# A change to a kernel

A Trainium2 kernel in raw Bass. Each change is traced through the code before it is run; then its result is given, and at the end why.

## The kernel

This version passes the check below. Lines that stand in the diff are not repeated here, as marked.

~~~python
import concourse.bass as bass
from concourse import mybir
from contextlib import ExitStack
B, L = 2048, 200
D_ID, D_CAT, D_USER = 64, 32, 32
D = D_ID + D_CAT
H1, H2 = 200, 80
BN_EPS = 1e-5
P = 128
SEQS = 2
GB = 16
QUARTERS = P // (SEQS * GB)
LQ = L // QUARTERS
SQ = SEQS * QUARTERS
GROUPS = B // GB
ROW = SEQS * L
TB = 4
BATCHES = [(a, min(TB, LQ - a)) for a in range(0, LQ, TB)]
# ... lines 19 to 26 stand in the diff
          emb_id, emb_cat, emb_user, att_w1, att_b1, att_w2, att_b2,
          fc1_w, fc1_b, bn1_g, bn1_b, bn1_m, bn1_v, fc2_w, fc2_b, bn2_g, bn2_b, bn2_m, bn2_v,
# ... lines 29 to 35 stand in the diff
            return ctx.enter_context(nc.sbuf_tensor(name, shape, dt))
        def pb(name, shape):
            return ctx.enter_context(nc.psum_tensor(name, shape, f32))
# ... lines 39 to 74 stand in the diff
        lane_w = sb("lane_w", [P, LQ])
# ... lines 76 to 84 stand in the diff
        fc3_bias = sb("fc3_bias", [P, 1])
        bn1 = sb("bn1", [H1C, 5, 2])
# ... lines 87 to 106 stand in the diff
        att_ready = sem("att_ready")
        candT_put = sem("candT_put")
        candT_taken = sem("candT_taken")
        tgt_put = sem("tgt_put")
        tgt_taken = sem("tgt_taken")
        idx_loaded = [sem(f"idx_loaded{u}") for u in range(2)]
        idx_step = sem("idx_step")
        idx_ready = sem("idx_ready")
        gathered = [[sem(f"gathered{u}_{j}") for j in range(NB)] for u in range(2)]
        tp_put = sem("tp_put")
        tp_taken = sem("tp_taken")
        w_row_ready = sem("w_row_ready")
        hid_put = sem("hid_put")
        hid_ready = sem("hid_ready")
        logit_add = sem("logit_add")
        logit_ready = sem("logit_ready")
        max_ready = sem("max_ready")
        exp_ready = sem("exp_ready")
        inv_ready = sem("inv_ready")
        prob_ready = sem("prob_ready")
        spread_put = sem("spread_put")
        lane_w_ready = sem("lane_w_ready")
        chunk_weighted = sem("chunk_weighted")
        chunk_pooled = sem("chunk_pooled")
        pooled_ready = sem("pooled_ready")
        pool_put = sem("pool_put")
        poolT_ready = sem("poolT_ready")
        bn_step = sem("bn_step")
        bn_sqrt = sem("bn_sqrt")
        bn_ready = sem("bn_ready")
        h1_put = sem("h1_put")
        h1_ready = sem("h1_ready")
        h2_put = sem("h2_put")
        h2_ready = sem("h2_ready")
        y_put = sem("y_put")
        fin_exp_in = sem("fin_exp_in")
        fin_exp = sem("fin_exp")
        fin_step = sem("fin_step")
        out_stored = sem("out_stored")
        block = ctx.enter_context(nc.Block())
        def groups(eng, body):
            body(0, 0, 0)
            body(1, 1, 0)
            with eng.Fori(1, GROUPS // 2) as t:
                body(2 * t, 0, t)
                body(2 * t + 1, 1, t)
            body(GROUPS, 0, GROUPS // 2)
        @block.sync
        def _(sp):
            def col(v):
                return v.rearrange("(n a) -> n a", a=1)
            sp.dma_start(idx_small[:, 0, :], cand_id.rearrange("(p c) -> p c", c=CH)).then_inc(small_loaded, 16)
# ... lines 159 to 176 stand in the diff
            sp.dma_start(fc3_bias[:, :], fc3_b.rearrange("(a n) -> a n", a=1).to_broadcast([P, 1])).then_inc(mlp_loaded, 16)
            sp.dma_start(score_s[:, :], score.rearrange("(p c) -> p c", c=CH)).then_inc(mlp_loaded, 16)
            for n, v in enumerate((fc1_b, bn1_g, bn1_b, bn1_m, bn1_v)):
                for c in range(2):
# ... lines 181 to 191 stand in the diff
        MLP_LOADS = 16 * (9 + 10 + 5)
        @block.gpsimd
        def _(pool):
            def gather(dst, table, at):
# ... lines 196 to 207 stand in the diff
                gather(cand_rows[:, c, D_ID:D], emb_cat, idx_fixed[:, 1, c:c + 1]).then_inc(small_gathered, 16)
                gather(user_rows[:, c, :], emb_user, idx_fixed[:, 2, c:c + 1]).then_inc(small_gathered, 16)
            def body(g, u, t):
                if isinstance(g, int) and g >= GROUPS:
# ... lines 212 to 217 stand in the diff
                    if chunks > need and not (isinstance(g, int) and g < 2):
                        pool.wait_ge(chunk_pooled, NC * (g - 2) + chunks)
# ... lines 220 to 230 stand in the diff
                k = c // TB
                if k >= 2:
                    pe.wait_ge(candT_taken, k - 1)
                for i in range(TB):
                    last = nc.tensor.transpose(tp[k % 2][0:D, i, :], cand_rows[:, c + i, :], ident[:, :])
                last.then_inc(candT_put, 1)
            for c in range(0, CH, TB):
                k = (CH + c) // TB
                pe.wait_ge(candT_taken, k - 1)
                for i in range(TB):
                    last = nc.tensor.transpose(tp[k % 2][0:D_USER, i, :], user_rows[:, c + i, :], ident[:, :])
                last.then_inc(candT_put, 1)
            pe.wait_ge(att_ready, 1)
            pe.wait_ge(candT_taken, CH // TB)
            for k in range(B // NT):
                if k >= 2:
                    pe.wait_ge(tgt_taken, k - 1)
                nc.tensor.matmul(hp[k % 2][0:D, :], w_tgt[:, :], candT[:, k * NT:(k + 1) * NT],
                                 start=True, stop=True).then_inc(tgt_put, 1)
            pe.wait_ge(candT_taken, 2 * CH // TB)
            pe.wait_ge(tgt_taken, B // NT)
            def body(g, u, t):
                first = isinstance(g, int) and g == 0
                last_one = isinstance(g, int) and g == GROUPS
                v = 1 - u
                if not first:
                    b = g - 1
                    pe.wait_ge(w_row_ready, b + 1)
                    pe.wait_ge(tp_taken, NB * (b + 1))
                    for i in range(GB + 1):
# ... lines 261 to 281 stand in the diff
                def gather_pooled():
# ... lines 283 to 297 stand in the diff
                            last = nc.tensor.transpose(tile[0:D, i, :], rows[u][:, a + i, :], ident[:, :])
                        last.then_inc(tp_put, 1)
                elif not first:
                    spread_weights()
                if not first:
                    gather_pooled()
            groups(pe, body)
            pe.wait_ge(mlp_loaded, MLP_LOADS)
            pe.wait_ge(poolT_ready, GROUPS)
            for k in range(B // NT):
                s = slice(k * NT, (k + 1) * NT)
                for c in range(2):
# ... lines 310 to 316 stand in the diff
                    last.then_inc(h1_put, 1)
                pe.wait_ge(h1_ready, 2 * (k + 1))
                if k:
                    pe.wait_ge(h2_ready, k)
                for c in range(2):
                    last = nc.tensor.matmul(lp[0:H2, :], fc2_s[:, c, :], h1T[:, c, :], start=(c == 0), stop=(c == 1))
                last.then_inc(h2_put, 1)
            pe.wait_ge(h2_ready, B // NT)
            for c in range(CH):
                last = nc.tensor.matmul(sp_m[:, c:c + 1], h2T[:, c::CH], fc3_s[:, :], start=True, stop=True)
            last.then_inc(y_put, 1)
        @block.scalar
        def _(act):
            for k in range(2 * CH // TB):
                act.wait_ge(candT_put, k + 1)
                w, dst = (D, candT) if k < CH // TB else (D_USER, userT)
                c = k * TB % CH
                act.activation(dst[:, :].rearrange("d (p c) -> d c p", c=CH)[:, c:c + TB, :],
                               tp[k % 2][0:w, :, :], ACT.Copy).then_inc(candT_taken, 1)
            act.wait_ge(att_loaded, 64)
            for k in range(B // NT):
                act.wait_ge(tgt_put, k + 1)
                act.activation(tgtT[:, k * NT:(k + 1) * NT], hp[k % 2][0:D, :], ACT.Identity,
                               bias=b1[:, :]).then_inc(tgt_taken, 1)
            act.wait_ge(tgt_taken, B // NT)
            def body(g, u, t):
                first = isinstance(g, int) and g == 0
                last_one = isinstance(g, int) and g == GROUPS
                b = g - 1
                if not first:
                    for i in range(GB):
                        act.wait_ge(hid_put, GB * b + i + 1)
                        if not (isinstance(b, int) and b == 0 and i < 2):
# ... lines 350 to 382 stand in the diff
            act.activation(bn1_w[:, 1, :], bn1_w[:, 0, :], ACT.Sqrt).then_inc(bn_sqrt, 1)
            act.activation(bn2_w[:, 1, :], bn2_w[:, 0, :], ACT.Sqrt).then_inc(bn_sqrt, 1)
            act.wait_ge(bn_ready, 1)
            for k in range(B // NT):
                for c in range(2):
                    act.wait_ge(h1_put, 2 * k + c + 1)
                    if k:
                        act.wait_ge(h2_put, k)
                    act.activation(h1T[:, c, :], hp[c][0:H1C, :], ACT.Relu, bias=bn1_w[:, 5, c:c + 1],
                                   scale=bn1_w[:, 3, c:c + 1]).then_inc(h1_ready, 1)
                act.wait_ge(h2_put, k + 1)
                act.activation(h2T[:, k * NT:(k + 1) * NT], lp[0:H2, :], ACT.Relu, bias=bn2_w[:, 5, :],
                               scale=bn2_w[:, 3, :]).then_inc(h2_ready, 1)
            act.wait_ge(fin_exp_in, 1)
            act.activation(fin[:, 1, :], fin[:, 0, :], ACT.Exp, scale=-1.0).then_inc(fin_exp, 1)
        @block.vector
        def _(dve):
            steps = [0]
            def link(ins, s=setup_step):
                steps[0] += 1
                ins.then_inc(s, 1)
                dve.wait_ge(s, steps[0])
            dve.wait_ge(small_loaded, 48)
            sizes = (N_ID, N_CAT, N_USER)
            for n, size in enumerate(sizes):
                last = nc.vector.tensor_scalar(idx_neg[:, n, :], idx_small[:, n, :], 0.0, float(size), ALU.is_lt, ALU.mult)
            link(last)
            link(nc.vector.tensor_tensor(idx_wrapped[:, :, :], idx_small[:, :, :], idx_neg[:, :, :], ALU.add))
            for n, size in enumerate(sizes):
# ... lines 412 to 437 stand in the diff
            nc.vector.tensor_tensor(w_tgt[:, :], w1_abcd[:, 1, :], w1_abcd[:, 2, :], ALU.subtract).then_inc(att_ready, 1)
            dve.wait_ge(att_ready, 1)
            dve.wait_ge(candT_taken, CH // TB)
            def body(g, u, t):
                first = isinstance(g, int) and g == 0
# ... lines 443 to 484 stand in the diff
                    nc.vector.tensor_reduce(pooled[:, :], partial[:, :, :].rearrange("p c d -> p d c"), AX,
                                            ALU.add).then_inc(pooled_ready, 1)
            body(0, 0, 0)
            body(1, 1, 0)
            with dve.Fori(1, GROUPS // 2 - 1) as t:
                body(2 * t, 0, t)
                body(2 * t + 1, 1, t)
            body(GROUPS - 2, 0, GROUPS // 2 - 1)
            body(GROUPS - 1, 1, GROUPS // 2 - 1)
            body(GROUPS, 0, GROUPS // 2)
            dve.wait_ge(mlp_loaded, MLP_LOADS)
            for src, w in ((bn1, bn1_w), (bn2, bn2_w)):
                last = nc.vector.tensor_scalar(w[:, 0, :], src[:, 4, :], BN_EPS, None, ALU.add)
            last.then_inc(bn_step, 1)
            dve.wait_ge(bn_sqrt, 2)
            steps[0] = 1
            for src, w in ((bn1, bn1_w), (bn2, bn2_w)):
                link(nc.vector.reciprocal(w[:, 2, :], w[:, 1, :]), bn_step)
                link(nc.vector.tensor_tensor(w[:, 3, :], w[:, 2, :], src[:, 1, :], ALU.mult), bn_step)
                link(nc.vector.tensor_tensor(w[:, 4, :], src[:, 0, :], src[:, 3, :], ALU.subtract), bn_step)
                link(nc.vector.tensor_tensor(w[:, 2, :], w[:, 4, :], w[:, 3, :], ALU.mult), bn_step)
                link(nc.vector.tensor_tensor(w[:, 5, :], w[:, 2, :], src[:, 2, :], ALU.add), bn_step)
            nc.vector.memset(fin[:, 7, :], 0.0).then_inc(bn_ready, 1)
            dve.wait_ge(bn_ready, 1)
            dve.wait_ge(y_put, 1)
            nc.vector.tensor_scalar(fin[:, 0, :], sp_m[:, 0:CH], fc3_bias[:, :], None, ALU.add).then_inc(fin_exp_in, 1)
            dve.wait_ge(fin_exp, 1)
            steps[0] = 0
            link(nc.vector.tensor_scalar(fin[:, 2, :], fin[:, 1, :], 1e-37, 1e37, ALU.max, ALU.min), fin_step)
            link(nc.vector.tensor_scalar(fin[:, 3, :], score_s[:, :], -1.0, 1.0, ALU.mult, ALU.add), fin_step)
            link(nc.vector.tensor_tensor(fin[:, 4, :], fin[:, 2, :], fin[:, 3, :], ALU.mult), fin_step)
            link(nc.vector.tensor_tensor(fin[:, 5, :], fin[:, 4, :], score_s[:, :], ALU.add), fin_step)
            link(nc.vector.reciprocal(fin[:, 6, :], fin[:, 5, :]), fin_step)
            nc.vector.tensor_tensor(fin[:, 7, :], fin[:, 6, :], score_s[:, :], ALU.mult).then_inc(fin_step, 1)
def kernel(**inputs):
    import numpy as np
    import concourse.bacc as bacc
    from concourse.bass_utils import run_bass_kernel_spmd
    def lanes(exp, ipv):
        x = np.stack([np.asarray(exp), np.asarray(ipv)]).reshape(SEQS, GROUPS, GB, QUARTERS, LQ)
        return x.transpose(1, 0, 3, 2, 4).reshape(GROUPS * P, LQ)
# ... lines 526 to 532 stand in the diff
        given[n] = inputs["L0_rec_" + n]
    arrays, args = {}, []
    for n, a in given.items():
        a = np.ascontiguousarray(a)
        arrays[f"in_{n}"] = a
        args.append(nc.dram_tensor(f"in_{n}", a.shape, mybir.dt.from_np(a.dtype), kind="ExternalInput").ap())
    args.append(nc.dram_tensor("out_0", (B, 1), mybir.dt.float32, kind="ExternalOutput").ap())
    build(nc, *args)
    r = run_bass_kernel_spmd(nc, [arrays], core_ids=[0])
    return r.results[0]["out_0"]
~~~

## The check

Each version is built for the chip and then run in the instruction-level simulator with its race detector on. The run must end, and the outputs must be finite and agree with the reference within bounds. A version can fail by a data race, a semaphore race, a deadlock, NaN or inf, wrong values, a read of memory that it has not written, or a refusal by the build. The simulator fills memory that was never written with NaN and refuses most reads of bytes that still belong to an earlier tile.

## Change 1, to the kernel above

~~~diff
--- before.py
+++ after.py
@@ -19,8 +19,17 @@
 NB = len(BATCHES)
 LC = 10
 NC = LQ // LC
+POOL_AFTER = {5: 0, 7: 1, 9: 2, 11: 3, 12: 4}
+PARTS = 3
+TBLOCK = 2
+OB = 3
+OBLOCKS = [BATCHES[m:m + TBLOCK] for m in range(0, NB, TBLOCK)]
+NO = len(OBLOCKS)
+AHEAD = 2
+LH = L // 2
+PIECES = 8
 CH = B // P
-EARLY = 4
+EARLY = 3
 H1C = H1 // 2
 NT = 512
 def build(nc, feat1, feat2, score, user_id, cand_id, cand_cat, seq_id, seq_cat,
@@ -29,7 +38,13 @@
           fc3_w, fc3_b, out):
     f32, i32 = mybir.dt.float32, mybir.dt.int32
     ALU, ACT, AX = mybir.AluOpType, mybir.ActivationFunctionType, mybir.AxisListType.X
+    bf16, f16 = mybir.dt.bfloat16, mybir.dt.float16
     N_ID, N_CAT, N_USER = emb_id.shape[0], emb_cat.shape[0], emb_user.shape[0]
+    CC = -(-N_CAT // P)
+    FULL = N_CAT // P
+    assert N_CAT <= 2048
+    PW = B * SQ * LQ // (PIECES * P)
+    cat_fixed = nc.dram_tensor("cat_fixed", (GROUPS, LQ * P), f16, kind="Internal").ap()
     ctx = ExitStack()
     with ctx:
         def sb(name, shape, dt=f32):
@@ -39,36 +54,48 @@
         def sem(name):
             return ctx.enter_context(nc.semaphore(name))
         ident = sb("ident", [P, P])
-        spread = sb("spread", [GB, SQ, P])
+        shift = sb("shift", [GB, 2 * P - GB])
         gather_lanes = sb("gather_lanes", [P, SEQS * GB])
         w1_abcd = sb("w1_abcd", [D, 4, D])
         w_seq = sb("w_seq", [D, D])
         w_tgt = sb("w_tgt", [D, D])
         b1 = sb("b1", [D, 1])
         w2 = sb("w2", [D, 1])
-        w2_cols = sb("w2_cols", [D, GB, GB])
         b2 = sb("b2", [GB, 1])
         idx_small = sb("idx_small", [P, 3, CH], i32)
         idx_neg = sb("idx_neg", [P, 3, CH])
         idx_wrapped = sb("idx_wrapped", [P, 3, CH])
         idx_fixed = sb("idx_fixed", [P, 3, CH], i32)
-        cand_rows = sb("cand_rows", [P, CH, D])
-        user_rows = sb("user_rows", [P, CH, D_USER])
         candT = sb("candT", [D, B])
         tgtT = sb("tgtT", [D, B])
-        userT = sb("userT", [D_USER, B])
-        poolT = sb("poolT", [D, SEQS, B])
-        idx_raw = [sb(f"idx_raw{u}", [P, 2, LQ], i32) for u in range(2)]
-        grp_neg = sb("grp_neg", [P, 2, LQ])
-        grp_wrapped = sb("grp_wrapped", [P, 2, LQ])
-        idx = [sb(f"idx{u}", [P, 2, LQ], i32) for u in range(2)]
+        smallT = sb("smallT", [D_USER + 2, B])
+        userT = smallT[0:D_USER, :]
+        late = sb("late", [P, SEQS * B])
+        poolT = late[0:D, :].rearrange("d (s b) -> d s b", s=SEQS)
+        assert 5 * PW <= SEQS * B
+        cat_raw = [late[:, n * PW:(n + 1) * PW].bitcast(i32) for n in range(2)]
+        cat_neg = late[:, 2 * PW:3 * PW]
+        cat_wrapped = late[:, 3 * PW:4 * PW]
+        cat_ok = [late[:, 4 * PW + n * PW // 2:4 * PW + (n + 1) * PW // 2].bitcast(f16) for n in range(2)]
+        table_row = sb("table_row", [P, CC])
+        table_row_i = sb("table_row_i", [P, CC], i32)
+        cat_parts = sb("cat_parts", [P, CC, PARTS, D_CAT], bf16)
+        cat_of = [sb(f"cat_of{u}", [P, LQ * P], f16) for u in range(2)]
+        onehot = [sb(f"onehot{n}", [P, CC, TBLOCK * TB * P], bf16) for n in range(OB)]
+        idx_raw = [sb(f"idx_raw{u}", [P, LQ], i32) for u in range(2)]
+        grp_neg = sb("grp_neg", [P, LQ])
+        grp_wrapped = sb("grp_wrapped", [P, LQ])
+        idx = [sb(f"idx{u}", [P, LQ], i32) for u in range(2)]
         rows = [sb(f"rows{u}", [P, LQ, D]) for u in range(2)]
-        seqT = [sb(f"seqT{u}", [D, GB, SQ, LQ]) for u in range(2)]
-        w_row = [sb(f"w_row{u}", [D, GB, D]) for u in range(2)]
+        cand_rows = rows[1][:, 0:CH, :]
+        user_rows = rows[1][:, CH:2 * CH, 0:D_USER]
+        cat_table = rows[1][:, 2 * CH:2 * CH + CC, 0:D_CAT]
+        cat_left = [rows[1][:, 2 * CH:2 * CH + CC, (1 + n) * D_CAT:(2 + n) * D_CAT] for n in range(2)]
+        seqT = sb("seqT", [D, GB, SQ, LQ])
+        w_row = sb("w_row", [D, GB, D])
         hid = [sb(f"hid{u}", [D, ROW]) for u in range(2)]
-        logit = sb("logit", [GB, SEQS, L])
         neg_max = sb("neg_max", [GB, SEQS])
-        expd = sb("expd", [GB, SEQS, L])
+        logitT = sb("logitT", [LH, ROW // LH * GB])
         exp_sum = sb("exp_sum", [GB, SEQS])
         inv_sum = sb("inv_sum", [GB, SEQS])
         prob = sb("prob", [GB, SEQS, L])
@@ -76,9 +103,7 @@
         weighted = sb("weighted", [P, LC, D])
         partial = sb("partial", [P, NC, D])
         pooled = sb("pooled", [P, D])
-        featT = sb("featT", [2, B])
-        fc1_f = sb("fc1_f", [2, H1])
-        fc1_u = sb("fc1_u", [D_USER, H1])
+        fc1_s = sb("fc1_s", [D_USER + 2, H1])
         fc1_x = sb("fc1_x", [D, 3, H1])
         fc2_s = sb("fc2_s", [H1C, 2, H2])
         fc3_s = sb("fc3_s", [H2, 1])
@@ -87,20 +112,35 @@
         bn2 = sb("bn2", [H2, 5, 1])
         bn1_w = sb("bn1_w", [H1C, 6, 2])
         bn2_w = sb("bn2_w", [H2, 6, 1])
-        h1T = sb("h1T", [H1C, 2, NT])
-        h2T = sb("h2T", [H2, B])
+        h1T = rows[0][0:H1C, :, :].rearrange("p l d -> p (l d)")[:, 0:2 * NT].rearrange("p (c n) -> p c n", c=2)
+        h2T = tgtT[0:H2, :]
         score_s = sb("score_s", [P, CH])
         fin = sb("fin", [P, 8, CH])
         tp = [pb(f"tp{u}", [P, TB, P]) for u in range(2)]
         hp = [pb(f"hp{u}", [P, 512]) for u in range(2)]
         lp = pb("lp", [P, 512])
-        sp_w = pb("sp_w", [P, 512])
-        sp_p = pb("sp_p", [P, 512])
-        sp_m = pb("sp_m", [P, 512])
+        cp = [pb(f"cp{u}", [P, 512]) for u in range(2)]
+        misc = pb("misc", [P, 512])
+        sp_w, sp_p, sp_m = misc[:, 0:LQ], misc[0:D, 64:64 + SEQS * GB], misc[:, 96:96 + CH]
+        lt = misc[0:LH, 128:128 + ROW // LH * GB]
         consts_made = sem("consts_made")
         att_loaded = sem("att_loaded")
         mlp_loaded = sem("mlp_loaded")
         small_loaded = sem("small_loaded")
+        cat_raw_loaded = [sem(f"cat_raw_loaded{n}") for n in range(2)]
+        cat_step = sem("cat_step")
+        cat_piece_ready = sem("cat_piece_ready")
+        cat_stored = [sem(f"cat_stored{n}") for n in range(PIECES)]
+        table_loaded = sem("table_loaded")
+        table_cleared = sem("table_cleared")
+        rows_numbered = sem("rows_numbered")
+        table_ready = sem("table_ready")
+        cat_spread = [sem(f"cat_spread{u}") for u in range(2)]
+        onehot_ready = sem("onehot_ready")
+        cat_put = sem("cat_put")
+        cat_taken = sem("cat_taken")
+        lt_taken = sem("lt_taken")
+        logits_put = sem("logits_put")
         small_fixed = sem("small_fixed")
         small_gathered = sem("small_gathered")
         setup_step = sem("setup_step")
@@ -159,18 +199,38 @@
             sp.dma_start(idx_small[:, 1, :], cand_cat.rearrange("(p c) -> p c", c=CH)).then_inc(small_loaded, 16)
             sp.dma_start(idx_small[:, 2, :], user_id.rearrange("(p c) -> p c", c=CH)).then_inc(small_loaded, 16)
             def load_idx(g, u):
-                sp.dma_start(idx_raw[u][:, 0, :], seq_id[bass.ds(g * P, P), :]).then_inc(idx_loaded[u], 16)
-                sp.dma_start(idx_raw[u][:, 1, :], seq_cat[bass.ds(g * P, P), :]).then_inc(idx_loaded[u], 16)
+                sp.dma_start(idx_raw[u][:, :], seq_id[bass.ds(g * P, P), :]).then_inc(idx_loaded[u], 16)
+            def spread_cat(g, u):
+                sp.dma_start(cat_of[u][:, :], cat_fixed[bass.ds(g, 1), :].to_broadcast([P, LQ * P])).then_inc(cat_spread[u], 16)
+            def load_piece(n):
+                if n >= 2:
+                    sp.wait_ge(cat_piece_ready, n - 1)
+                sp.dma_start(cat_raw[n % 2], seq_cat[n * P:(n + 1) * P, :]).then_inc(cat_raw_loaded[n % 2], 16)
+            def store_piece(n):
+                sp.wait_ge(cat_piece_ready, n + 1)
+                k = GROUPS // PIECES
+                sp.dma_start(cat_fixed[n * k:(n + 1) * k, :].rearrange("g (r c) -> (g r) c", c=PW),
+                             cat_ok[n % 2]).then_inc(cat_stored[n], 16)
+            load_piece(0)
             load_idx(0, 0)
+            load_piece(1)
             load_idx(1, 1)
+            sp.wait_ge(table_cleared, 1)
+            sp.dma_start(cat_table[:, 0:FULL, :], emb_cat[0:FULL * P, :].rearrange("(c p) d -> p c d", p=P)).then_inc(table_loaded, 16)
+            if N_CAT > FULL * P:
+                sp.dma_start(cat_table[0:N_CAT - FULL * P, FULL, :], emb_cat[FULL * P:, :]).then_inc(table_loaded, 16)
+            store_piece(0)
+            sp.wait_ge(cat_stored[0], 16)
+            spread_cat(0, 0)
+            spread_cat(1, 1)
             sp.dma_start(w1_abcd[:, :, :], att_w1.rearrange("(a p) n -> p a n", p=D)).then_inc(att_loaded, 16)
             sp.dma_start(b1[:, :], col(att_b1)).then_inc(att_loaded, 16)
             sp.dma_start(w2[:, :], att_w2).then_inc(att_loaded, 16)
             sp.dma_start(b2[:, :], att_b2.rearrange("(a n) -> a n", a=1).to_broadcast([GB, 1])).then_inc(att_loaded, 16)
-            sp.dma_start(featT[0:1, :], feat1.rearrange("(a n) -> a n", a=1)).then_inc(mlp_loaded, 16)
-            sp.dma_start(featT[1:2, :], feat2.rearrange("(a n) -> a n", a=1)).then_inc(mlp_loaded, 16)
-            sp.dma_start(fc1_f[:, :], fc1_w[0:2, :]).then_inc(mlp_loaded, 16)
-            sp.dma_start(fc1_u[:, :], fc1_w[2:2 + D_USER, :]).then_inc(mlp_loaded, 16)
+            sp.dma_start(smallT[D_USER:D_USER + 1, :], feat1.rearrange("(a n) -> a n", a=1)).then_inc(mlp_loaded, 16)
+            sp.dma_start(smallT[D_USER + 1:D_USER + 2, :], feat2.rearrange("(a n) -> a n", a=1)).then_inc(mlp_loaded, 16)
+            sp.dma_start(fc1_s[D_USER:D_USER + 2, :], fc1_w[0:2, :]).then_inc(mlp_loaded, 16)
+            sp.dma_start(fc1_s[0:D_USER, :], fc1_w[2:2 + D_USER, :]).then_inc(mlp_loaded, 16)
             sp.dma_start(fc1_x[:, :, :], fc1_w[2 + D_USER:, :].rearrange("(a p) n -> p a n", p=D)).then_inc(mlp_loaded, 16)
             sp.dma_start(fc2_s[:, :, :], fc2_w.rearrange("(a p) n -> p a n", p=H1C)).then_inc(mlp_loaded, 16)
             sp.dma_start(fc3_s[:, :], fc3_w).then_inc(mlp_loaded, 16)
@@ -181,11 +241,19 @@
                     sp.dma_start(bn1[:, n, c:c + 1], col(v)[c * H1C:(c + 1) * H1C, :]).then_inc(mlp_loaded, 16)
             for n, v in enumerate((fc2_b, bn2_g, bn2_b, bn2_m, bn2_v)):
                 sp.dma_start(bn2[:, n, :], col(v)).then_inc(mlp_loaded, 16)
+            for n in range(2, PIECES):
+                load_piece(n)
+                store_piece(n - 1)
+            store_piece(PIECES - 1)
+            for n in range(1, PIECES):
+                sp.wait_ge(cat_stored[n], 16)
             with sp.Fori(1, GROUPS // 2) as t:
                 for u in range(2):
                     g = 2 * t + u
                     sp.wait_ge(idx_ready, g - 1)
                     load_idx(g, u)
+                    sp.wait_ge(onehot_ready, NO * (g - 1))
+                    spread_cat(g, u)
             sp.wait_ge(fin_step, 6)
             sp.dma_start(out.rearrange("(p c) a -> p (c a)", c=CH), fin[:, 7, :]).then_inc(out_stored, 16)
             sp.wait_ge(out_stored, 16)
@@ -196,12 +264,13 @@
                 return pool.indirect_dma_start(out=dst, out_offset=None, in_=table,
                                                in_offset=bass.IndirectOffsetOnAxis(ap=at, axis=0))
             pool.memset(ident[:, :], 0.0).then_inc(consts_made, 1)
-            pool.memset(spread[:, :, :], 0.0).then_inc(consts_made, 1)
+            pool.memset(shift[:, :], 0.0).then_inc(consts_made, 1)
             pool.wait_ge(consts_made, 2)
             pool.affine_select(out=ident[:, :], in_=ident[:, :], compare_op=ALU.not_equal, fill=1.0, base=0,
                                pattern=[[-1, P]], channel_multiplier=1).then_inc(consts_made, 1)
-            pool.affine_select(out=spread[:, :, :], in_=spread[:, :, :], compare_op=ALU.not_equal, fill=1.0, base=0,
-                               pattern=[[-GB, SQ], [1, P]], channel_multiplier=-1).then_inc(consts_made, 1)
+            pool.affine_select(out=shift[:, :], in_=shift[:, :], compare_op=ALU.not_equal, fill=1.0, base=GB - P,
+                               pattern=[[1, 2 * P - GB]], channel_multiplier=-1).then_inc(consts_made, 1)
+            pool.iota(table_row_i[:, :], pattern=[[P, CC]], base=0, channel_multiplier=1).then_inc(rows_numbered, 1)
             pool.wait_ge(small_fixed, 1)
             for c in range(CH):
                 gather(cand_rows[:, c, 0:D_ID], emb_id, idx_fixed[:, 0, c:c + 1]).then_inc(small_gathered, 16)
@@ -212,6 +281,11 @@
                     return
                 pool.wait_ge(idx_ready, g + 1)
                 pool.nop(nofuse=True)
+                if isinstance(g, int) and g == 1:
+                    pool.wait_ge(candT_put, 2 * CH // TB)
+                    pool.nop(nofuse=True)
+                    pool.wait_ge(table_ready, 1)
+                    pool.nop(nofuse=True)
                 need = 0
                 for j, (a, n) in enumerate(BATCHES):
                     chunks = (a + n + LC - 1) // LC
@@ -220,11 +294,11 @@
                         pool.nop(nofuse=True)
                         need = chunks
                     for l in range(a, a + n):
-                        gather(rows[u][:, l, 0:D_ID], emb_id, idx[u][:, 0, l:l + 1]).then_inc(gathered[u][j], 16)
-                        gather(rows[u][:, l, D_ID:D], emb_cat, idx[u][:, 1, l:l + 1]).then_inc(gathered[u][j], 16)
+                        gather(rows[u][:, l, 0:D_ID], emb_id, idx[u][:, l:l + 1]).then_inc(gathered[u][j], 16)
             groups(pool, body)
         @block.tensor
         def _(pe):
+            pe.wait_ge(table_ready, 1)
             pe.wait_ge(consts_made, 4)
             pe.wait_ge(small_gathered, 16 * 3 * CH)
             for c in range(0, CH, TB):
@@ -261,21 +335,46 @@
                         if i < GB:
                             if not (isinstance(b, int) and b == 0 and i < 2):
                                 pe.wait_ge(hid_ready, GB * b + i - 1)
-                            nc.tensor.matmul(hp[i % 2][0:D, 0:ROW], w_row[v][:, i, :],
-                                             seqT[v][:, i, :, :].rearrange("d q l -> d (q l)"),
+                            nc.tensor.matmul(hp[i % 2][0:D, 0:ROW], w_row[:, i, :],
+                                             seqT[:, i, :, :].rearrange("d q l -> d (q l)"),
                                              start=True, stop=True).then_inc(hid_put, 1)
                         if i >= 1:
                             pe.wait_ge(hid_ready, GB * b + i)
                             if i == 1 and not (isinstance(b, int) and b == 0):
-                                pe.wait_ge(logit_ready, b)
-                            nc.tensor.matmul(lp[0:GB, 0:ROW], w2_cols[:, i - 1, :], hid[(i - 1) % 2][:, :],
-                                             start=(i == 1), stop=(i == GB)).then_inc(logit_add, 1)
+                                pe.wait_ge(lt_taken, b)
+                            for c in range(ROW // LH):
+                                last = nc.tensor.matmul(lt[:, c * GB + i - 1:c * GB + i],
+                                                        hid[(i - 1) % 2][:, c * LH:(c + 1) * LH], w2[:, :],
+                                                        start=True, stop=True)
+                            last.then_inc(logit_add, 1)
+                def turn_logits():
+                    pe.wait_ge(lt_taken, b + 1)
+                    if not (isinstance(b, int) and b == 0):
+                        pe.wait_ge(logit_ready, b)
+                    for c in range(ROW // LH):
+                        last = nc.tensor.transpose(lp[0:GB, c * LH:(c + 1) * LH], logitT[:, c * GB:(c + 1) * GB],
+                                                   ident[0:LH, 0:LH])
+                    last.then_inc(logits_put, 1)
+                def look_up(j):
+                    a, n = BATCHES[j]
+                    m = j // TBLOCK
+                    pe.wait_ge(onehot_ready, NO * g + m + 1)
+                    if not (isinstance(g, int) and g == 0 and j < 2):
+                        pe.wait_ge(cat_taken, NB * g + j - 1)
+                    for i in range(n):
+                        at = (a + i - OBLOCKS[m][0][0]) * P
+                        for c in range(CC):
+                            last = nc.tensor.matmul(cp[(u + j) % 2][:, i * PARTS * D_CAT:(i + 1) * PARTS * D_CAT],
+                                                    onehot[m % OB][:, c, at:at + P],
+                                                    cat_parts[:, c, :, :].rearrange("p k d -> p (k d)"),
+                                                    start=(c == 0), stop=(c == CC - 1))
+                    last.then_inc(cat_put, 1)
                 def spread_weights():
                     pe.wait_ge(prob_ready, b + 1)
                     if not (isinstance(b, int) and b == 0):
                         pe.wait_ge(lane_w_ready, b)
                     for q in range(SQ):
-                        last = nc.tensor.matmul(sp_w[:, 0:LQ], spread[:, q, :],
+                        last = nc.tensor.matmul(sp_w, shift[:, P - GB * (q + 1):2 * P - GB * (q + 1)],
                                                 prob[:, q // QUARTERS, (q % QUARTERS) * LQ:(q % QUARTERS + 1) * LQ],
                                                 start=(q == 0), stop=(q == SQ - 1))
                     last.then_inc(spread_put, 1)
@@ -283,15 +382,23 @@
                     pe.wait_ge(pooled_ready, b + 1)
                     if not (isinstance(b, int) and b == 0):
                         pe.wait_ge(poolT_ready, b)
-                    nc.tensor.matmul(sp_p[0:D, 0:SEQS * GB], pooled[:, :], gather_lanes[:, :],
+                    nc.tensor.matmul(sp_p, pooled[:, :], gather_lanes[:, :],
                                      start=True, stop=True).then_inc(pool_put, 1)
+                if not last_one:
+                    for j in range(AHEAD):
+                        look_up(j)
+                if not first:
+                    turn_logits()
                 if not last_one:
                     for j, (a, n) in enumerate(BATCHES):
                         if j == EARLY and not first:
                             spread_weights()
+                        if j + AHEAD < NB:
+                            look_up(j + AHEAD)
                         k = NB * g + j
                         tile = tp[(u + j) % 2]
-                        pe.wait_ge(gathered[u][j], 32 * n * (t + 1))
+                        pe.wait_ge(gathered[u][j], 16 * n * (t + 1))
+                        pe.wait_ge(cat_taken, k + 1)
                         if not (isinstance(g, int) and g == 0 and j < 2):
                             pe.wait_ge(tp_taken, k - 1)
                         for i in range(n):
@@ -310,7 +417,7 @@
                     if k:
                         pe.wait_ge(h1_ready, 2 * (k - 1) + c + 1)
                     m = slice(c * H1C, (c + 1) * H1C)
-                    parts = [(fc1_f[:, m], featT[:, s]), (fc1_u[:, m], userT[:, s]), (fc1_x[:, 0, m], candT[:, s]),
+                    parts = [(fc1_s[:, m], smallT[:, s]), (fc1_x[:, 0, m], candT[:, s]),
                              (fc1_x[:, 1, m], poolT[:, 0, s]), (fc1_x[:, 2, m], poolT[:, 1, s])]
                     for n, (w, x) in enumerate(parts):
                         last = nc.tensor.matmul(hp[c][0:H1C, :], w, x, start=(n == 0), stop=(n == len(parts) - 1))
@@ -350,33 +457,38 @@
                             act.wait_ge(logit_add, GB * b + i - 1)
                         act.activation(hid[i % 2][:, :], hp[i % 2][0:D, 0:ROW], ACT.Relu,
                                        bias=tgtT[:, bass.ds(b * GB + i, 1)]).then_inc(hid_ready, 1)
+                    act.wait_ge(logit_add, GB * (b + 1))
+                    if not (isinstance(b, int) and b == 0):
+                        act.wait_ge(logits_put, b)
+                    act.activation(logitT[:, :], lt, ACT.Copy).then_inc(lt_taken, 1)
                     act.wait_ge(max_ready, b + 1)
-                    if not (isinstance(b, int) and b == 0):
-                        act.wait_ge(prob_ready, b)
                     for s in range(SEQS):
-                        act.activation(expd[:, s, :], logit[:, s, :], ACT.Exp, bias=neg_max[:, s:s + 1],
+                        act.activation(prob[:, s, :], prob[:, s, :], ACT.Exp, bias=neg_max[:, s:s + 1],
                                        accum_out=exp_sum[:, s:s + 1]).then_inc(exp_ready, 1)
                 def lane_weights():
                     act.wait_ge(spread_put, b + 1)
                     if not (isinstance(b, int) and b == 0):
                         act.wait_ge(pooled_ready, b)
-                    act.activation(lane_w[:, :], sp_w[:, 0:LQ], ACT.Copy).then_inc(lane_w_ready, 1)
+                    act.activation(lane_w[:, :], sp_w, ACT.Copy).then_inc(lane_w_ready, 1)
                 if not last_one:
                     for j, (a, n) in enumerate(BATCHES):
                         if j == EARLY and not first:
                             lane_weights()
                         act.wait_ge(tp_put, NB * g + j + 1)
-                        if j == 0 and not (isinstance(g, int) and g < 2):
-                            act.wait_ge(hid_put, GB * (g - 1))
-                        act.activation(seqT[u][:, :, :, a:a + n].rearrange("d b q l -> d q b l"),
+                        if j == 0 and not first:
+                            act.wait_ge(hid_put, GB * g)
+                        act.activation(seqT[:, :, :, a:a + n].rearrange("d b q l -> d q b l"),
                                        tp[(u + j) % 2][0:D, 0:n, :].rearrange("d l (q b) -> d q b l", q=SQ),
                                        ACT.Copy).then_inc(tp_taken, 1)
                 elif not first:
                     lane_weights()
                 if not first:
+                    if isinstance(b, int) and b == 0:
+                        for n in range(PIECES):
+                            act.wait_ge(cat_stored[n], 16)
                     act.wait_ge(pool_put, b + 1)
                     act.activation(poolT[:, :, bass.ds(b * GB, GB)],
-                                   sp_p[0:D, 0:SEQS * GB].rearrange("d (s b) -> d s b", s=SEQS),
+                                   sp_p.rearrange("d (s b) -> d s b", s=SEQS),
                                    ACT.Copy).then_inc(poolT_ready, 1)
             groups(act, body)
             act.wait_ge(bn_step, 1)
@@ -412,26 +524,39 @@
                 last = nc.vector.tensor_scalar(idx_fixed[:, n, :], idx_wrapped[:, n, :], 0.0, float(size - 1), ALU.max, ALU.min)
             last.then_inc(small_fixed, 1)
             def fix_idx(g, u):
-                dve.wait_ge(idx_loaded[u], 16 * (g - u) + 32)
-                for n, size in enumerate((N_ID, N_CAT)):
-                    last = nc.vector.tensor_scalar(grp_neg[:, n, :], idx_raw[u][:, n, :], 0.0, float(size), ALU.is_lt, ALU.mult)
-                last.then_inc(idx_step, 1)
+                dve.wait_ge(idx_loaded[u], 8 * (g - u) + 16)
+                nc.vector.tensor_scalar(grp_neg[:, :], idx_raw[u][:, :], 0.0, float(N_ID), ALU.is_lt, ALU.mult).then_inc(idx_step, 1)
                 dve.wait_ge(idx_step, 2 * g + 1)
-                nc.vector.tensor_tensor(grp_wrapped[:, :, :], idx_raw[u][:, :, :], grp_neg[:, :, :], ALU.add).then_inc(idx_step, 1)
+                nc.vector.tensor_tensor(grp_wrapped[:, :], idx_raw[u][:, :], grp_neg[:, :], ALU.add).then_inc(idx_step, 1)
                 dve.wait_ge(idx_step, 2 * g + 2)
                 if not (isinstance(g, int) and g < 2):
                     dve.wait_ge(tp_put, NB * (g - 1))
-                for n, size in enumerate((N_ID, N_CAT)):
-                    last = nc.vector.tensor_scalar(idx[u][:, n, :], grp_wrapped[:, n, :], 0.0, float(size - 1), ALU.max, ALU.min)
-                last.then_inc(idx_ready, 1)
+                nc.vector.tensor_scalar(idx[u][:, :], grp_wrapped[:, :], 0.0, float(N_ID - 1), ALU.max, ALU.min).then_inc(idx_ready, 1)
             fix_idx(0, 0)
+            def fix_piece(n):
+                dve.wait_ge(cat_raw_loaded[n % 2], 16 * (n // 2 + 1))
+                nc.vector.tensor_scalar(cat_neg, cat_raw[n % 2], 0.0, float(N_CAT), ALU.is_lt, ALU.mult).then_inc(cat_step, 1)
+                dve.wait_ge(cat_step, 2 * n + 1)
+                nc.vector.tensor_tensor(cat_wrapped, cat_raw[n % 2], cat_neg, ALU.add).then_inc(cat_step, 1)
+                dve.wait_ge(cat_step, 2 * n + 2)
+                if n >= 2:
+                    dve.wait_ge(cat_stored[n - 2], 16)
+                nc.vector.tensor_scalar(cat_ok[n % 2], cat_wrapped, 0.0, float(N_CAT - 1), ALU.max, ALU.min).then_inc(cat_piece_ready, 1)
+            nc.vector.memset(cat_table[:, :, :], 0.0).then_inc(table_cleared, 1)
+            fix_piece(0)
+            dve.wait_ge(table_loaded, 16 * (1 + (N_CAT > FULL * P)))
+            link(nc.vector.tensor_copy(cat_parts[:, :, 0, :], cat_table[:, :, :]))
+            link(nc.vector.tensor_tensor(cat_left[0], cat_table[:, :, :], cat_parts[:, :, 0, :], ALU.subtract))
+            link(nc.vector.tensor_copy(cat_parts[:, :, 1, :], cat_left[0]))
+            link(nc.vector.tensor_tensor(cat_left[1], cat_left[0], cat_parts[:, :, 1, :], ALU.subtract))
+            dve.wait_ge(rows_numbered, 1)
+            nc.vector.tensor_copy(table_row[:, :], table_row_i[:, :])
+            nc.vector.tensor_copy(cat_parts[:, :, 2, :], cat_left[1]).then_inc(table_ready, 1)
+            dve.wait_ge(table_ready, 1)
+            for n in range(1, PIECES):
+                fix_piece(n)
             dve.wait_ge(att_loaded, 64)
-            nc.vector.memset(w2_cols[:, :, :], 0.0).then_inc(setup_step, 1)
             nc.vector.tensor_tensor(w_seq[:, :], w1_abcd[:, 0, :], w1_abcd[:, 2, :], ALU.add)
-            steps[0] += 1
-            dve.wait_ge(setup_step, steps[0])
-            nc.vector.tensor_copy(w2_cols[:, :, :].rearrange("d a b -> d (a b)")[:, 0::GB + 1],
-                                  w2[:, :].to_broadcast([D, GB]))
             dve.wait_ge(consts_made, 4)
             nc.vector.tensor_reduce(gather_lanes[:, :].rearrange("p (s b) -> p s b", s=SEQS),
                                     ident[:, :].rearrange("p (s q b) -> p s b q", s=SEQS, q=QUARTERS), AX, ALU.add)
@@ -443,42 +568,84 @@
                 last_one = isinstance(g, int) and g == GROUPS
                 b = g - 1
                 v = 1 - u
+                def make_onehot(m):
+                    if m == 0:
+                        dve.wait_ge(cat_spread[u], 16 * (t + 1))
+                    k = NO * g + m
+                    if m >= OB:
+                        dve.wait_ge(cat_put, NB * g + TBLOCK * (m - OB + 1))
+                    elif not first:
+                        dve.wait_ge(cat_put, NB * g)
+                    lo = OBLOCKS[m][0][0] * P
+                    w = sum(n for _, n in OBLOCKS[m]) * P
+                    for c in range(CC):
+                        last = nc.vector.tensor_scalar(onehot[m % OB][:, c, 0:w], cat_of[u][:, lo:lo + w],
+                                                       table_row[:, c:c + 1], None, ALU.is_equal)
+                    last.then_inc(onehot_ready, 1)
+                def take_cat(j):
+                    a, n = BATCHES[j]
+                    dve.wait_ge(cat_put, NB * g + j + 1)
+                    nc.vector.tensor_reduce(rows[u][:, a:a + n, D_ID:D],
+                                            cp[(u + j) % 2][:, 0:n * PARTS * D_CAT].rearrange(
+                                                "p (l k d) -> p l d k", k=PARTS, d=D_CAT), AX, ALU.add).then_inc(cat_taken, 1)
+                def refill(j):
+                    m = (j + 1) // TBLOCK + OB - 1
+                    if (j + 1) % TBLOCK == 0 and OB <= m < NO:
+                        make_onehot(m)
+                def pool_chunk(c):
+                    if c == 0:
+                        dve.wait_ge(lane_w_ready, b + 1)
+                    if not (isinstance(b, int) and b == 0 and c == 0):
+                        dve.wait_ge(chunk_pooled, NC * b + c)
+                    ls = slice(c * LC, (c + 1) * LC)
+                    nc.vector.tensor_tensor(weighted[:, :, :], rows[v][:, ls, :],
+                                            lane_w[:, ls].unsqueeze(2).to_broadcast([P, LC, D]),
+                                            ALU.mult).then_inc(chunk_weighted, 1)
+                    dve.wait_ge(chunk_weighted, NC * b + c + 1)
+                    nc.vector.tensor_reduce(partial[:, c, :], weighted[:, :, :].rearrange("p l d -> p d l"), AX,
+                                            ALU.add).then_inc(chunk_pooled, 1)
                 if not last_one:
-                    if not (isinstance(g, int) and g < 2):
-                        dve.wait_ge(hid_put, GB * (g - 1))
-                    for i in range(GB):
-                        last = nc.vector.scalar_tensor_tensor(
-                            out=w_row[u][:, i, :], in0=w1_abcd[:, 3, :], scalar=candT[:, bass.ds(g * GB + i, 1)],
-                            in1=w_seq[:, :], op0=ALU.mult, op1=ALU.add)
-                    last.then_inc(w_row_ready, 1)
+                    make_onehot(0)
+                    make_onehot(1)
+                    for m in range(2, OB):
+                        make_onehot(m)
+                    for j in range(AHEAD):
+                        take_cat(j)
+                        refill(j)
                 if not first:
-                    dve.wait_ge(logit_add, GB * (b + 1))
-                    nc.vector.tensor_scalar(logit[:, :, :].rearrange("b s l -> b (s l)"), lp[0:GB, 0:ROW], b2[:, :], None,
+                    dve.wait_ge(logits_put, b + 1)
+                    if not (isinstance(b, int) and b == 0):
+                        dve.wait_ge(spread_put, b)
+                    nc.vector.tensor_scalar(prob[:, :, :].rearrange("b s l -> b (s l)"), lp[0:GB, 0:ROW], b2[:, :], None,
                                             ALU.add).then_inc(logit_ready, 1)
                     dve.wait_ge(logit_ready, b + 1)
-                    nc.vector.tensor_reduce(neg_max[:, :], logit[:, :, :], AX, ALU.max, negate=True).then_inc(max_ready, 1)
+                    nc.vector.tensor_reduce(neg_max[:, :], prob[:, :, :], AX, ALU.max, negate=True).then_inc(max_ready, 1)
+                if not last_one and not (isinstance(g, int) and g == GROUPS - 1):
+                    fix_idx(g + 1, v)
+                if not first:
                     dve.wait_ge(exp_ready, SEQS * (b + 1))
                     nc.vector.reciprocal(inv_sum[:, :], exp_sum[:, :]).then_inc(inv_ready, 1)
                     dve.wait_ge(inv_ready, b + 1)
-                    if not (isinstance(b, int) and b == 0):
-                        dve.wait_ge(spread_put, b)
                     for s in range(SEQS):
-                        last = nc.vector.tensor_scalar(prob[:, s, :], expd[:, s, :], inv_sum[:, s:s + 1], None, ALU.mult)
+                        last = nc.vector.tensor_scalar(prob[:, s, :], prob[:, s, :], inv_sum[:, s:s + 1], None, ALU.mult)
                     last.then_inc(prob_ready, 1)
-                if not last_one and not (isinstance(g, int) and g == GROUPS - 1):
-                    fix_idx(g + 1, v)
+                if not last_one:
+                    if not first:
+                        dve.wait_ge(hid_put, GB * g)
+                    for i in range(GB):
+                        last = nc.vector.scalar_tensor_tensor(
+                            out=w_row[:, i, :], in0=w1_abcd[:, 3, :], scalar=candT[:, bass.ds(g * GB + i, 1)],
+                            in1=w_seq[:, :], op0=ALU.mult, op1=ALU.add)
+                    last.then_inc(w_row_ready, 1)
+                    for j in range(AHEAD, NB):
+                        take_cat(j)
+                        refill(j)
+                        if j in POOL_AFTER and not first:
+                            pool_chunk(POOL_AFTER[j])
+                else:
+                    for c in range(NC):
+                        pool_chunk(c)
                 if not first:
-                    dve.wait_ge(lane_w_ready, b + 1)
-                    for c in range(NC):
-                        if not (isinstance(b, int) and b == 0 and c == 0):
-                            dve.wait_ge(chunk_pooled, NC * b + c)
-                        ls = slice(c * LC, (c + 1) * LC)
-                        nc.vector.tensor_tensor(weighted[:, :, :], rows[v][:, ls, :],
-                                                lane_w[:, ls].unsqueeze(2).to_broadcast([P, LC, D]),
-                                                ALU.mult).then_inc(chunk_weighted, 1)
-                        dve.wait_ge(chunk_weighted, NC * b + c + 1)
-                        nc.vector.tensor_reduce(partial[:, c, :], weighted[:, :, :].rearrange("p l d -> p d l"), AX,
-                                                ALU.add).then_inc(chunk_pooled, 1)
                     dve.wait_ge(chunk_pooled, NC * (b + 1))
                     if not (isinstance(b, int) and b == 0):
                         dve.wait_ge(pool_put, b)
@@ -526,7 +693,8 @@
     nc = bacc.Bacc("TRN2", target_bir_lowering=False, num_devices=1)
     given = {n: inputs[n] for n in ("r_num_feat1", "r_num_feat2", "r_score", "r_user_id", "r_cand_item_id", "r_cand_item_cat")}
     given["seq_item_id"] = lanes(inputs["r_exp_item_id"], inputs["r_ipv_item_id"])
-    given["seq_item_cat"] = lanes(inputs["r_exp_item_cat"], inputs["r_ipv_item_cat"])
+    cats = lanes(inputs["r_exp_item_cat"], inputs["r_ipv_item_cat"]).reshape(GROUPS, P, LQ).transpose(0, 2, 1)
+    given["seq_item_cat"] = cats.reshape(PIECES * P, -1)
     for n in ("emb_item_id", "emb_item_cat", "emb_user", "att_w1", "att_b1", "att_w2", "att_b2",
               "fc1_w", "fc1_b", "bn1_g", "bn1_b", "bn1_m", "bn1_v",
               "fc2_w", "fc2_b", "bn2_g", "bn2_b", "bn2_m", "bn2_v", "fc3_w", "fc3_b"):
~~~

### Trace

1. Hunks, in order.
- Constants: POOL_AFTER, PARTS=3, TBLOCK=2, OB=3, 7 OBLOCKS, AHEAD=2, LH=100, PIECES=8, EARLY 4→3.
- DRAM scratch `cat_fixed`; PW=2048·8·50/1024=800.
- SBUF: `shift`, `smallT`, `late` (poolT and cat_* views), `cat_of`, three `onehot`, `cat_parts`. Single `seqT`/`w_row`; aliases in `rows[1]`, `rows[0]` (h1T), `tgtT` (h2T).
- PSUM: tp×2, hp×2, lp, cp×2, misc = 8 banks. New semaphores.
- SP: category pieces, table load, `spread_cat`. Pool: shift, iota, gates on g=1, category gathers removed.
- PE: `lt` columns, `turn_logits`, `look_up`. ACT: `logitT`, exp in place, `cat_stored` waits.
- DVE: `fix_piece`, table split, reordered body. Host: category layout.

2. Shapes. BATCHES has 13 entries, the last of 2; NB=13, NC=5. `late` needs 5·800=4000 ≤ 4096. `cat_ok` is 400 words as f16, 800 values; indices under 2048 are exact in f16. One piece covers 16 groups: 16·6400 = 128·800, matching `"g (r c) -> (g r) c"`, and the host layout (group, l, lane) matches the `l*P+lane` columns used by `at`.

3. Space. Fixed large tensors: candT, tgtT, smallT 24576; late 16384; cat_of 25600; rows 38400; seqT 25600; w_row 6144; the rest about 22 KB, giving about 158.5 KB. Each CC adds 6144+192+8 bytes. With CC=8 the sum is about 209.2 KB against about 212,800 bytes. N_CAT is not printed, so the exact total cannot be formed; nothing printed shows an overflow. The aliases need 2·CH+CC=32+CC ≤ 50 rows, which holds, since `assert N_CAT <= 2048` keeps CC at 16 or less.

4. `shift`: the value is 16−128−p+x, so the one is at x=p+112. The slice for q starts at 112−16q, giving column j=p+16q. That is the old spread matrix; q=7 starts at 0 and q=0 ends at 240, inside the tensor.

5. Setup order, looking for a cycle. SP waits `table_cleared`; DVE reaches the memset after small loads and idx 0, both issued earlier by SP. SP then issues the table, and `store_piece(0)` needs `cat_piece_ready` 1, produced before DVE waits `table_loaded`. For n=2, `load_piece(2)` needs ready≥1 and `store_piece(1)` needs 2; `fix_piece(2)` needs `cat_stored[0]`, already waited by SP. Piece 7 follows likewise. `att_loaded` DMAs precede that loop. PE's new `table_ready` wait depends on no PE work. No cycle.

6. Does reuse of `rows[1]` overlap? cand_rows holds rows 0–15, user_rows 16–31, the table and remainders from 32, in disjoint column thirds. Pool's g=1 gathers wait `candT_put` 8 and `table_ready`, the latter signalled after the last remainder read. DVE's g=1 `take_cat` waits `cat_put`, issued by PE after those transposes.

7. `late`: ACT's first poolT write waits all eight `cat_stored`, each following its DVE fixes and loads. Every poolT column is written later by 128 groups. h1T follows `h1_put`, itself behind `poolT_ready` 128, so rows[0] is dead. h2T overwrites tgtT, whose readers are earlier ACT activations; ACT's `h2_put` wait covers them, as PE reaches that increment only after `poolT_ready` 128.

8. Category look-up. One-hot [table row, lane] is the bf16 stationary, 96 bf16 columns move; four l's take 384 of 512 columns. Each l finishes its c-chain before the next `start`, so cleared bits harm nothing that still accumulates. `take_cat` sums three parts over k, restoring nearly all the fp32 mantissa.

9. One-hot slots. j=1 refills m=3, waiting cat_put NB·g+2: blocks in slot 0 used batches 0,1. j=3,5,7 make m=4,5,6; j=9 gives 7, excluded. For m<3 in later groups the wait is NB·g, all old look-ups. `onehot_ready` totals 7 per group, matching PE's `NO * g + m + 1`. cp alternates through (u+j)%2: g=0 ends on slot 0 and g=1 starts on 1. Look-up j waits j−1 takes, thus the take of j−2.

10. Middle group as a deadlock test. PE: hidden loop, look_up 0 and 1, turn_logits. DVE: takes 0 and 1, then `logits_put`, then max; ACT exp; DVE prob and w_row. PE at j=0 and 1 issues look-ups 2 and 3, needing only takes 0 and 1. At j=2, look_up(4) needs take 2, which DVE reaches after prob, fed by look_up(2). Spread at j=3 has prob. Chunk 0 after take 5 needs lane_w, which ACT computes after transposes 0–2; their gathers need chunks of g−2 and `idx_ready` g+1, both finished in body g−1. At the end PE awaits pooled_ready and DVE has cat_put through j=12. It advances. At g=128 `turn_logits`, spread and pooling still run, and DVE does all five chunks.

11. Logits. `lt` column c·16+i−1 holds 100 positions; ACT copies after logit_add 16(b+1) and logits_put b. Four transposes with ident[0:100,0:100] refill lp in s,l order. PE waits lt_taken b before rewriting lt, and logit_ready b before rewriting lp.

12. Does misc collide between PE and ACT? Spread follows the lt_taken wait in turn_logits; gather_pooled follows pooled_ready, which needs lane_w_ready. After gather_pooled, ACT reads sp_p while PE enters the next hidden loop. The first lt write waits `hid_ready, GB * b + i` with i=1, an activation issued after that sp_p read; the Trainium skill gives ScalarE a strict FIFO queue, and back-to-back ACTIVATEs may overlap by about 93 ns. The semaphore then fires only after the later activation completes, well past the read. After the last group `poolT_ready` 128 is waited explicitly.

13. Single seqT and w_row: ACT waits hid_put 16g before batch 0 and DVE waits the same before w_row. PE's readers wait w_row_ready and tp_taken. Prob in place: DVE waits spread_put b before the new logits; ACT writes after max_ready; the removed `prob_ready` wait is covered because max_ready follows the earlier normalisation on DVE.

14. Semaphore sharing. `idx_loaded` needs 8(g−u)+16: 16, 32, and so on; reload follows idx_ready g−1. `cat_spread[u]` reload follows onehot_ready 7(g−1), after the earlier wait was met. `gathered` gives 16n per visit and PE waits 16n(t+1). Pieces alternate after cat_piece_ready.

15. DVE reads its own `take_cat` result in chunks a body later: lane_w_ready follows spread on PE, which follows the previous group's `cat_taken` waits, so the chain is ordered. table_row precedes the waited table_ready on the same queue. MLP loads are still 9+10+5. fc1_s rows 0–31 user and 32–33 features match smallT.

16. Weighing: no fault found. The riskiest new access is PE's lt write in the shared misc bank beside ACT's sp_p read, closed by `pe.wait_ge(hid_ready, GB * b + i)`. What remains open is the SBUF total through CC. The forecast is a pass.

Verdict before the run: it passes the check (chance of passing: 82 in 100).

### Result

The version passed the check.

## Why change 1 passed

A near version deadlocked:

~~~text
DeadlockException: Deadlock detected!
simulate(): machine quiescent with 11 timeline(s) still parked — deadlock:
  Core 0: PE waits for DVE, DVE waits for PE.
  The program has branches, so an instruction said to be still to come may never run.
  Core 0: PE is stuck at I-1534 (EventSemaphore, just before kernel.py:367): onehot_ready (Sem122) is 6 and must be >= 7. DVE I-4788 (TensorScalarPtr, kernel.py:582) would add 1, but comes 9 instructions after I-4778, where DVE is stuck; 29 more instructions would add to it.
[cut]
~~~

From that version to this one:

~~~diff
--- before.py
+++ after.py
@@ -589,4 +589,8 @@
                                             cp[(u + j) % 2][:, 0:n * PARTS * D_CAT].rearrange(
                                                 "p (l k d) -> p l d k", k=PARTS, d=D_CAT), AX, ALU.add).then_inc(cat_taken, 1)
+                def refill(j):
+                    m = (j + 1) // TBLOCK + OB - 1
+                    if (j + 1) % TBLOCK == 0 and OB <= m < NO:
+                        make_onehot(m)
                 def pool_chunk(c):
                     if c == 0:
@@ -608,4 +612,5 @@
                     for j in range(AHEAD):
                         take_cat(j)
+                        refill(j)
                 if not first:
                     dve.wait_ge(logits_put, b + 1)
@@ -635,7 +640,5 @@
                     for j in range(AHEAD, NB):
                         take_cat(j)
-                        m = (j + 1) // TBLOCK + OB - 1
-                        if (j + 1) % TBLOCK == 0 and OB <= m < NO:
-                            make_onehot(m)
+                        refill(j)
                         if j in POOL_AFTER and not first:
                             pool_chunk(POOL_AFTER[j])
~~~

The place most easily broken is the count of one-hot blocks. PE's look-up of block m waits `pe.wait_ge(onehot_ready, NO * g + m + 1)` with `NO` 7, so DVE must make all seven blocks in every group.

DVE makes m=0, 1, 2 first and the rest in `refill`, where j=1, 3, 5, 7 give m=3, 4, 5, 6. With `AHEAD` 2, j=1 falls in the first take loop. The `refill(j)` there makes m=3, and `make_onehot` waits for `cat_put` at `NB * g + 2`, which comes from the two look-ups that PE issues ahead of `turn_logits`.

The near version refilled only in `range(AHEAD, NB)`, so m=3 was never made. Group 0 then had blocks 0, 1, 2, 4, 5, 6: six increments. Its m=3 look-ups needed 4 and could pass on block 4's increment (any wrong values from that: not run). The m=6 look-up, batch 12, needs 7: the message has `onehot_ready` "is 6 and must be >= 7". DVE is likely parked in `take_cat(12)`, which waits for `cat_put` 13, so each engine waits on the other. The next increment comes only after I-4778, where DVE is stuck, likely in the next group's body.

The rule, a wait whose increments are never issued parks for ever, comes from the code and the message.

The trace in hindsight. Step 9 decided it: it lists j=1, 3, 5, 7 making blocks 3 to 6 and counts 7 increments per group against PE's wait, exactly the count the near version missed. Step 10 then runs the PE and DVE order and finds that it advances; the recount agrees. 

Step 3 rested on `N_CAT`, which is not printed: the total stayed open in CC. The pass settles that the build found room for the run's table size. Step 12's ordering of the `sp_p` read before the new `lt` write leaned on the ScalarE queue being strict FIFO and on a later activation's semaphore. The simulator raised no race there; that settles nothing about the chip.

To carry over. When a loop that also feeds a counted semaphore is split into a look-ahead part and a remainder, list for each iteration which increments it issues and check that every block of the consumer's count is still produced, in the split-off part too.
